# A change to a kernel

A Trainium2 kernel in raw Bass. Each change is traced through the code before it is run; then its result is given, and at the end why.

## The inputs

The reference program's inputs, by name, type and shape:

~~~text
L0_attn_x: float32 [16, 512, 128]
L0_attn_W_attn: float32 [384, 128]
L0_attn_W_proj: float32 [128, 128]
L0_ffn_router_w: float32 [128, 8]
L0_ffn_router_b: float32 [8]
L0_ffn_w1: float32 [8, 128, 512]
L0_ffn_b1: float32 [8, 512]
L0_ffn_w2: float32 [8, 512, 128]
L0_ffn_b2: float32 [8, 128]
L1_attn_in_proj_w: float32 [128, 256]
L1_attn_in_proj_b: float32 [256]
L1_attn_conv_w: float32 [128, 1, 3]
L1_attn_conv_b: float32 [128]
L1_attn_logit_a: float32 [128]
L1_attn_ssm_b: float32 [128]
L1_attn_ssm_c: float32 [128]
L1_attn_ssm_d: float32 [128]
L1_attn_out_proj_w: float32 [128, 128]
L1_attn_out_proj_b: float32 [128]
L1_attn_ln_w: float32 [128]
L1_attn_ln_b: float32 [128]
L1_ffn_gate_w: float32 [8, 128]
L1_ffn_rms_w: float32 [128]
L1_ffn_W1: float32 [8, 352, 128]
L1_ffn_W2: float32 [8, 352, 128]
L1_ffn_W3: float32 [8, 128, 352]
~~~

## The kernel

This version passes the check below. Parts that the changes do not touch are left out, as marked.

~~~python
from contextlib import ExitStack
import numpy as np
import concourse.bass as bass
from concourse import mybir
F32 = mybir.dt.float32
BF16 = mybir.dt.bfloat16
F16 = mybir.dt.float16
I32 = mybir.dt.int32
ALU = mybir.AluOpType
ACT = mybir.ActivationFunctionType
AX = mybir.AxisListType.X
P = 128
C = 128
T = 512
NB = 16
TT = T // P
# ... lines 17 to 24 left out
W = [T - P * j for j in range(TT)]
E = 8
KTOP = 256
BITS = 30
DE = 352
FC = [128, 128, 96]
YP = C + E
def attention(nc, x_all, ident, x_in, w_attnT, qkv_scr, max_scr, y_scr, c_ident, c_identb, c_maskq, c_maskk, c_rows, nb=NB):
    with ExitStack() as ctx:
        def sb(name, shape, dt):
            return ctx.enter_context(nc.sbuf_tensor(name, shape, dt))
        def sem(name):
            return ctx.enter_context(nc.semaphore(name))
# ... lines 38 to 52 left out
        zeros = sb("zeros", [P, T], F32)
# ... lines 54 to 88 left out
        s_ex = sem("exp_done")
        s_pv = sem("pv_done")
        s_yc = sem("y_copied")
# ... lines 92 to 125 left out
        block = ctx.enter_context(nc.Block())
        @block.sync
        def _(sp):
# ... lines 129 to 137 left out
            def place(n, b):
# ... lines 139 to 183 left out
        def _(pool):
# ... lines 185 to 209 left out
        def _(pe):
# ... lines 211 to 291 left out
        def _(dve):
# ... lines 293 to 361 left out
        def _(act):
# ... lines 363 to 384 left out
            def step(n, b, st, last):
                u = G * b + st - 2
                if there(u):
                    if there(u - 2):
                        act.wait_ge(s_pv, u - 1)
                    for k in range(EN):
# ... lines 391 to 393 left out
                        if j < 2:
                            src, dst = bank[:, :, 0:W[j]], pr[:, h0:h0 + 2, :]
                        elif j == 2:
                            src, dst = bank[:], pr[:].rearrange("p (a h) q -> p a (h q)", a=2)
                        else:
                            src, dst = bank[:, 0], pr[:].rearrange("p h q -> p (h q)")
# ... lines 400 to 438 left out
    def run(self, dve, src, s, b, eps=EPS):
# ... lines 440 to 466 left out
def project(nc, x_all, y_scr, rec_scr, w_projT, xbuf, rw, rb, tab, sctab, sc, ident, nb):
    nt = nb * TT
    nd = nb * H * T // P
    with ExitStack() as ctx:
        sb = lambda name, shape, dt: ctx.enter_context(nc.sbuf_tensor("pj_" + name, shape, dt))
        sem = lambda name: ctx.enter_context(nc.semaphore("pj_" + name))
# ... lines 473 to 488 left out
        s_w, s_sum, s_inv, s_rw, s_y, s_pr, s_x1, s_chain, s_rs, s_x1st, s_set, s_xn, s_tr, s_xT, s_lr, s_lg, s_c, s_ex, s_sc = (
# ... lines 490 to 495 left out
        block = ctx.enter_context(nc.Block())
        some = lambda s, lo=0, hi=nb: not isinstance(s, int) or lo <= s < hi
        @block.sync
        def _(sp):
# ... lines 500 to 510 left out
            def load(n, b):
                one = bass.ds(b, 1)
                sp.dma_start(num[n][:], y_scr[one, 0:D].rearrange("b r h q -> (b r h) q")).then_inc(s_ld[n], 16)
                src = rec_scr[one].rearrange("b h q -> b (h q)")
# ... lines 515 to 530 left out
        def _(pool):
            pool.memset(mhalf[:], -0.5).then_inc(s_set, 1)
            pool.wait_ge(s_set, 1)
            def step(n, s):
                if some(s):
                    pool.wait_ge(s_ld[n], 16 * (s - n) + 32)
                    if some(s, 2):
                        pool.wait_ge(s_pr, s - 1)
                    pool.tensor_tensor(y[n][:], num[n][:], rec[n][:], ALU.mult).then_inc(s_y, 1)
                if some(s - 1):
                    pool.wait_ge(s_chain, Norm.OPS * s)
                    if some(s - 1, 1):
                        pool.wait_ge(s_xn, s - 1)
                    pool.tensor_tensor(rstd[:], nrm.veps[:], mhalf[:], ALU.pow).then_inc(s_rs, 1)
            lead_pairs(nb + 2, pool, step, 4)
        @block.tensor
        def _(pe):
# ... lines 548 to 571 left out
        def _(dve):
# ... lines 573 to 610 left out
        def _(act):
            def step(n, s):
                if some(s):
                    act.wait_ge(s_x1, s + 1)
                    act.dma_start(xbuf[:, bass.ds(TT * s, TT), :], x_all[:, bass.ds(TT * s, TT), :]).then_inc(s_x1st, 16)
                if some(s - 2):
                    act.wait_ge(s_tr, s - 1)
                    if some(s - 2, 2):
                        act.wait_ge(s_lr, s - 3)
                    act.activation(xT[n][:], psX[n][:], ACT.Copy).then_inc(s_xT, 1)
            lead_pairs(nb + 2, act, step, 4)
            act.wait_ge(s_c, 2)
            act.activation(ex[:], lg[:], ACT.Exp).then_inc(s_ex, 1)
            act.wait_ge(s_x1st, 16 * nb)
def choose(nc, sc, ident, cst, idx, nb):
    nt = nb * TT
    nj = nt * E // P
    BITS = 30
    with ExitStack() as ctx:
        sb = lambda name, shape, dt: ctx.enter_context(nc.sbuf_tensor("ch_" + name, shape, dt))
        sem = lambda name: ctx.enter_context(nc.semaphore("ch_" + name))
# ... lines 632 to 640 left out
        tri = sb("tri", [P, P], BF16)
        ones = sb("ones", [P, P], BF16)
        strict = sb("strict", [nt, nt], BF16)
        pwf = sb("pwf", [P, BITS], F32)
        pwi = sb("pwi", [P, BITS], I32)
        iota = sb("iota", [nt, KTOP], F32)
        tileno = sb("tileno", [nt, E], BF16)
# ... lines 648 to 661 left out
        oh = sb("oh", [nt, E, KTOP], BF16)
# ... lines 663 to 670 left out
        s_cst, s_tr, s_cp, s_cnt, s_tot, s_thr, s_thrT, s_masks, s_pre, s_sel, s_pin, s_pinc, s_off, s_oh, s_look, s_c = (
            sem(n) for n in ("consts", "turned", "scT_ready", "counted", "total", "thr_ready", "thr_turned", "masks",
                             "prefixes", "selected", "pin_ready", "pin_copied", "offsets", "onehots", "looked", "chain"))
        block = ctx.enter_context(nc.Block())
        @block.sync
        def _(sp):
            for dst, name in ((same, "c_same"), (tri, "c_tri"), (ones, "c_ones"), (strict, "c_strict"), (pwf, "c_pwf"),
                              (pwi, "c_pwi"), (iota, "c_iota"), (tileno, "c_tileno"), (slotno, "c_slotno")):
                sp.dma_start(dst[:], cst[name][0:dst.shape[0], 0:dst.shape[1]]).then_inc(s_cst, 16)
        @block.tensor
        def _(pe):
# ... lines 682 to 709 left out
        def _(dve):
            chain = [0]
# ... lines 712 to 771 left out
def expert_choice(nc, idx, tab, sctab, w1, b1, w2, b2, xbuf, ident, nb):
    nt = nb * TT
    FT = 4
    with ExitStack() as ctx:
        sb = lambda name, shape, dt: ctx.enter_context(nc.sbuf_tensor("ec_" + name, shape, dt))
        sem = lambda name: ctx.enter_context(nc.semaphore("ec_" + name))
        xg = sb("xg", [P, 2 * E, C], F32)
        gg = sb("gg", [P, 2 * E * E], F32)
        w1s = [sb(f"w1s{i}", [P, FT * P], F32) for i in range(2)]
        w2s = [sb(f"w2s{i}", [P, FT, C], F32) for i in range(2)]
# ... lines 782 to 790 left out
        s_b, s_tr, s_xT, s_h, s_hT, s_o, s_t, s_ctr, s_sc = (sem(n) for n in (
            "biases", "turned", "xT_ready", "h_ready", "hT_ready", "o_ready", "tmp_ready",
            "contrib", "scattered"))
        s_w = [sem(f"weights{n}") for n in range(2)]
        s_xg = [sem(f"rows_gathered{e}") for e in range(3)]
        s_gg = [sem(f"gates_gathered{e}") for e in range(3)]
        block = ctx.enter_context(nc.Block())
# ... lines 798 to 801 left out
        def _(pool):
            def gather(e):
                offs = [bass.IndirectOffsetOnAxis(ap=idx[:, k:k + 1], axis=0) for k in (2 * e, 2 * e + 1)]
                for k, off in zip((2 * e, 2 * e + 1), offs):
                    pool.indirect_dma_start(xg[:, k, :], None, tabr, off).then_inc(s_xg[e % 3], 16)
                for k, off in zip((2 * e, 2 * e + 1), offs):
                    pool.indirect_dma_start(gg[:, E * k:E * k + E], None, sctr, off).then_inc(s_gg[e % 3], 16)
            gather(0)
            gather(1)
            for e in range(E):
                if e + 2 < E:
                    gather(e + 2)
                pool.wait_ge(s_ctr, e + 1)
                if e:
                    pool.wait_ge(s_sc, 32 * e)
                for k in (2 * e, 2 * e + 1):
                    off = bass.IndirectOffsetOnAxis(ap=idx[:, k:k + 1], axis=0)
                    pool.indirect_dma_start(xr, off, ctr[:, k, :], None, compute_op=ALU.add).then_inc(s_sc, 16)
            pool.wait_ge(s_sc, 32 * E)
        @block.sync
        def _(sp):
            sp.dma_start(b1s[:], b1).then_inc(s_b, 16)
            sp.dma_start(b2s[:], b2.partition_broadcast(P)).then_inc(s_b, 16)
            def load(n, e):
                sp.dma_start(w1s[n][:], w1[bass.ds(e, 1)].rearrange("e c f -> (e c) f")).then_inc(s_w[n], 16)
                sp.dma_start(w2s[n][:], w2[bass.ds(e, 1)].rearrange("e f t c -> (e f) t c")).then_inc(s_w[n], 16)
            load(0, 0)
            load(1, 1)
            with sp.Fori(0, E // 2 - 1) as i:
                for n in range(2):
                    sp.wait_ge(s_o, 2 * i + n + 1)
                    load(n, 2 * i + n + 2)
        @block.tensor
        def _(pe):
            def body(n, e, last):
                pe.wait_ge(s_xg[e % 3], 32 * (e // 3 + 1))
                pe.wait_ge(s_xT, e)
                for h in range(2):
                    i = pe.transpose(psX[n][:, P * h:P * h + P], xg[:, bass.ds(2 * e + h, 1), :].rearrange("p a c -> p (a c)"), ident[:])
                i.then_inc(s_tr, 1)
                pe.wait_ge(s_xT, e + 1)
                pe.wait_ge(s_w[n], 32 * (half(e, n) + 1))
                pe.wait_ge(s_hT, e)
                for f in range(FT):
                    i = pe.matmul(psH[n][:, f // 2, 2 * P * (f % 2):2 * P * (f % 2) + 2 * P], w1s[n][:, P * f:P * f + P], xT[n][:],
                                  start=True, stop=True)
                i.then_inc(s_h, 1)
                pe.wait_ge(s_hT, e + 1)
                pe.wait_ge(s_ctr, e)
                for h in range(2):
                    for f in range(FT):
                        i = pe.matmul(psO[n][:, h], hT[n][:, f, P * h:P * h + P], w2s[n][:, f], start=(f == 0), stop=(f == FT - 1))
                i.then_inc(s_o, 1)
            for e in range(E):
                body(e % 2, e, e == E - 1)
        @block.scalar
        def _(act):
            act.wait_ge(s_b, 32)
            def body(n, e, last):
                act.wait_ge(s_tr, e + 1)
                act.activation(xT[n][:], psX[n][:], ACT.Copy).then_inc(s_xT, 1)
                act.wait_ge(s_h, e + 1)
                for f in range(FT):
                    i = act.activation(hT[n][:, f], psH[n][:, f // 2, 2 * P * (f % 2):2 * P * (f % 2) + 2 * P], ACT.Relu,
                                       bias=b1s[:, bass.ds(e, 1), f:f + 1].rearrange("p a b -> p (a b)"))
                i.then_inc(s_hT, 1)
            for e in range(E):
                body(e % 2, e, e == E - 1)
        @block.vector
        def _(dve):
            dve.wait_ge(s_b, 32)
            def body(n, e, last):
                dve.wait_ge(s_o, e + 1)
                dve.wait_ge(s_ctr, e)
                for h in range(2):
                    i = dve.tensor_tensor(tmp[:, h], psO[n][:, h], b2s[:, bass.ds(e, 1), :].rearrange("p a c -> p (a c)"), ALU.add)
                i.then_inc(s_t, 1)
                dve.wait_ge(s_gg[e % 3], 32 * (e // 3 + 1))
                dve.wait_ge(s_t, e + 1)
                for h in range(2):
                    i = dve.tensor_scalar(ctr[:, bass.ds(2 * e + h, 1), :].rearrange("p a c -> p (a c)"), tmp[:, h],
                                          gg[:, bass.ds((2 * E + 1) * e + E * h, 1)], None, ALU.mult)
                i.then_inc(s_ctr, 1)
            for e in range(E):
                body(e % 2, e, e == E - 1)
def skewed(eng, nb, fn):
# ... lines 888 to 891 left out
        for n in range(2):
            fn(2 * i + n + 2, n)
    for s in (nb, nb + 1):
# ... lines 895 to 901 stand in the diff
        two = lambda name, shape, dt=F32: [sb(f"{name}{i}", shape, dt) for i in range(2)]
        win_s = sb("win", [P, 2 * C], F32)
        wout_s = sb("wout", [P, C], F32)
        prm_s = sb("prm", [P, 10], F32)
        col = lambda k: prm_s[:, k:k + 1]
        BU, BV, W0, W1, W2, CB, LA, SB, SC, SD = range(10)
        rows_s = sb("rows", [P, 3, TT, C], F32)
# ... lines 909 to 921 left out
        ps = lambda n: ctx.enter_context(nc.psum_tensor("mx_" + n, [P, T], F32))
        psX = ps("psX")
        psU = [ps("psU0"), ps("psU1")]
# ... lines 925 to 934 stand in the diff
        def _(sp):
            for dst, src in ((win_s[:], win), (wout_s[:], wout), (prm_s[:], prm)):
                sp.dma_start(dst, src).then_inc(s_w, 16)
            for k in range(3):
                for t in range(TT):
                    sp.dma_start(rows_s[:, k, t], rows[k:k + 1].partition_broadcast(P)).then_inc(s_w, 16)
            def load(n, b):
                sp.dma_start(x_all[:, bass.ds(TT * b, TT), :], xbuf[:, bass.ds(TT * b, TT), :]).then_inc(s_ld[n], 16)
            for n in range(2):
                load(n, n)
            with sp.Fori(0, nb // 2 - 1) as i:
# ... lines 946 to 951 stand in the diff
            for n in range(2):
                pool.memset(vs[n][:], 0.0).then_inc(s_set, 1)
            pool.wait_ge(s_set, 3)
            pool.wait_ge(s_w, 16 * 15)
            def step(s, n):
# ... lines 957 to 961 left out
                if live(s - 2, nb):
                    b = s - 2
                    pool.wait_ge(s_n2, Norm.OPS * b + 8)
                    pool.wait_ge(s_hn, b)
                    pool.tensor_tensor(rs2[:], nr2.veps[:], mhalf[:], ALU.pow).then_inc(s_r2, 1)
                if live(s - 2, nb):
                    b = s - 2
                    pool.wait_ge(s_x3, b)
                    pool.tensor_tensor(t2[n][:], x_all[:, bass.ds(TT * b, TT), :], rows_s[:, 2], ALU.add).then_inc(s_t2, 1)
                    pool.wait_ge(s_hn, b + 1)
                    pool.tensor_tensor(t1[n][:], hn[n][:], rows_s[:, 1], ALU.mult).then_inc(s_t1, 1)
                if live(s, nb):
                    pool.wait_ge(s_xn, s + 1)
                    pool.wait_ge(s_h, s - 1) if not isinstance(s, int) or s >= 2 else None
# ... lines 976 to 978 left out
        def _(pe):
            pe.wait_ge(s_w, 16 * 15)
            def step(s, n):
                m = 1 - n
                if live(s, nb):
                    pe.wait_ge(s_xn, s + 1)
                    pe.wait_ge(s_xT, s)
                    for t in range(TT):
                        i = pe.transpose(psX[:, P * t:P * t + P], xn[n][:, t], ident[:])
                    i.then_inc(s_tr, 1)
                if live(s - 1, nb):
                    b = s - 1
                    pe.wait_ge(s_z, b + 1)
                    pe.wait_ge(s_h, b - 1) if not isinstance(b, int) or b >= 2 else None
# ... lines 993 to 995 left out
                if live(s, nb):
                    pe.wait_ge(s_xT, s + 1)
                    pe.wait_ge(s_vs, s - 1) if not isinstance(s, int) or s >= 2 else None
                    pe.matmul(psV[n][:], win_s[:, C:2 * C], xT[n][:], start=True, stop=True).then_inc(s_v, 1)
# ... lines 1000 to 1003 left out
        def _(act):
            act.wait_ge(s_w, 16 * 15)
# ... lines 1006 to 1027 left out
        def _(dve):
# ... lines 1029 to 1036 left out
            def step(s, n):
# ... lines 1038 to 1042 left out
                if live(s - 2, nb):
# ... lines 1044 to 1047 left out
                    dve.tensor_tensor(ho[n][:], psO[n][:].rearrange("p (t c) -> p t c", t=TT), xo[n][:], ALU.add).then_inc(s_h, 1)
                    dve.wait_ge(s_h, b + 1)
                    nr2.run(dve, lambda t: ho[n][:, t], s_n2, b)
                if live(s - 1, nb):
                    b = s - 1
                    dve.wait_ge(s_c0, b + 1)
                    dve.wait_ge(s_c, 3 * b)
                    dve.scalar_tensor_tensor(out=c0[m][:], in0=vs[m][:, 0:T], scalar=col(W0), in1=c0[m][:], op0=ALU.mult, op1=ALU.add)\
                       .then_inc(s_c, 1)
                    dve.wait_ge(s_c, 3 * b + 1)
                    dve.wait_ge(s_dv, b)
                    dve.scalar_tensor_tensor(out=vl[m][:], in0=vs[m][:, 2:T + 2], scalar=col(W2), in1=c0[m][:], op0=ALU.mult, op1=ALU.add)\
                       .then_inc(s_c, 1)
                    dve.wait_ge(s_c, 3 * b + 2)
                    dve.wait_ge(s_ys, b)
                    dve.tensor_tensor_scan(hs[m][:], decayb[:], vl[m][:], 0.0, ALU.mult, ALU.add).then_inc(s_c, 1)
                    dve.wait_ge(s_c, 3 * b + 3)
                    dve.wait_ge(s_dv, b + 1)
                    dve.scalar_tensor_tensor(out=hs[m][:], in0=hs[m][:], scalar=bc[:, 0:1], in1=dv[m][:], op0=ALU.mult, op1=ALU.add)\
                       .then_inc(s_y, 1)
                if live(s - 2, nb):
                    b = s - 2
                    dve.wait_ge(s_r2, b + 1)
                    dve.wait_ge(s_t1, b)
                    for t in range(TT):
                        i = dve.tensor_scalar(hn[n][:, t], ho[n][:, t], nr2.mean[:, t:t + 1], rs2[:, t:t + 1], ALU.subtract, ALU.mult)
                    i.then_inc(s_hn, 1)
                if live(s, nb):
                    dve.wait_ge(s_r1, s + 1)
                    dve.wait_ge(s_tr, s - 1) if not isinstance(s, int) or s >= 2 else None
                    dve.wait_ge(s_xo, s - 1) if not isinstance(s, int) or s >= 2 else None
                    for t in range(TT):
                        i = dve.tensor_scalar(xn[n][:, t], x_all[:, bass.ds(TT * s + t, 1), :].rearrange("p a c -> p (a c)"),
# ... lines 1081 to 1088 left out
                       .then_inc(s_z, 1)
                if live(s - 2, nb):
                    b = s - 2
                    dve.wait_ge(s_t1, b + 1)
# ... lines 1093 to 1106 stand in the diff
        y = [sb(f"y{i}", [P, TT, C], F32) for i in range(2)]
        rows = sb("rows", [P, nt, YP], F32)
        acc_a, acc_b = (sb(n, [P, nt], F32) for n in ("acc_a", "acc_b"))
        yT = [sb(f"yT{i}", [P, T], F32) for i in range(2)]
        zeros = sb("zeros", [P, YP], F32)
        lg = sb("lg", [P, nt, E], F32)
        oh = [sb(f"oh{i}", [P, nt, E], F32) for i in range(2)]
        pen = sb("pen", [P, nt, E], F32)
        top = [sb(f"top{i}", [P, nt], F32) for i in range(2)]
# ... lines 1116 to 1129 stand in the diff
            outp = out[0:nt * P].rearrange("(p t) c -> p t c", p=P)
            q = nt // 4
            for k in range(4):
                sp.wait_ge(s_base, k + 1)
# ... lines 1134 to 1140 stand in the diff
            pool.memset(zeros[:], 0.0).then_inc(s_set, 1)
            pool.wait_ge(s_set, 2)
            pool.wait_ge(s_c, 6)
            pool.tensor_tensor(rstd[:], veps[:], mhalf[:], ALU.pow).then_inc(s_p, 1)
            pool.wait_ge(s_c, 9)
            pool.tensor_tensor(r2[:], b_[:], mhalf[:], ALU.pow).then_inc(s_p, 1)
            def keep(n, b):
                pool.wait_ge(s_y, b + 1)
                pool.tensor_tensor(rows[:, bass.ds(TT * b, TT), 0:C], y[n][:], zeros[:, 0:C].unsqueeze(1).to_broadcast([P, TT, C]),
                                   ALU.add).then_inc(s_kept, 1)
            lead_pairs(nb, pool, keep)
        @block.vector
        def _(dve):
            chain = [0]
            def link(ins):
                chain[0] += 1
                ins.then_inc(s_c, 1)
                dve.wait_ge(s_c, chain[0])
            for t in range(nt):
                i = dve.bn_stats(stats[:, t], x_all[:, t])
# ... lines 1161 to 1168 left out
            link(dve.tensor_scalar(veps[:], var[:], 1.0 / C, EPS, ALU.mult, ALU.add))
            dve.wait_ge(s_p, 1)
            dve.tensor_scalar(acc_a[:], rstd[:], 1.0, None, ALU.add)
            link(dve.tensor_tensor(a_[:], var[:], rstd[:], ALU.mult))
# ... lines 1173 to 1179 stand in the diff
            dve.wait_ge(s_p, 2)
            link(dve.tensor_tensor(ry[:], rstd[:], r2[:], ALU.mult))
            base = chain[0]
            def make(n, b, used):
                if used is not None:
                    dve.wait_ge(s_tr, used)
                    dve.wait_ge(s_kept, used)
                for t in range(TT):
                    k = TT * b + t
                    i = dve.tensor_scalar(y[n][:, t], x_all[:, bass.ds(k, 1), :].rearrange("p a c -> p (a c)"),
                                          mean[:, bass.ds(k, 1)], ry[:, bass.ds(k, 1)], ALU.subtract, ALU.mult)
                i.then_inc(s_y, 1)
            def keep(n, b):
                dve.wait_ge(s_lr, b + 1)
                dve.tensor_copy(lg[:, bass.ds(TT * b, TT), :], psL[n][:]).then_inc(s_lg, 1)
# ... lines 1195 to 1200 left out
            dve.wait_ge(s_lg, nb)
            for k in range(4):
                for t in range(nt // 4 * k, nt // 4 * (k + 1)):
                    i = dve.tensor_scalar(x_all[:, t], x_all[:, t], acc_a[:, t:t + 1], acc_b[:, t:t + 1], ALU.mult, ALU.add)
                i.then_inc(s_base, 1)
# ... lines 1206 to 1214 left out
            dve.wait_ge(s_ex, 1)
# ... lines 1216 to 1222 left out
            dve.wait_ge(s_kept, nb)
            dve.tensor_tensor(rows[:, :, C:YP], oh[0][:], oh[1][:], ALU.add).then_inc(s_wf, 1)
        @block.tensor
        def _(pe):
            pe.wait_ge(s_set, 3)
            def turn(n, b):
                for t in range(TT):
                    k = pe.transpose(psX[n][:, P * t:P * t + P], y[n][:, t], ident[:])
                k.then_inc(s_tr, 1)
            def logits(n, b):
                for t in range(TT):
                    k = pe.matmul(psL[n][:, t], yT[n][:, P * t:P * t + P], gws[:], start=True, stop=True)
                k.then_inc(s_lr, 1)
            def step(n, s):
                if not isinstance(s, int) or s >= 2:
                    pe.wait_ge(s_yT, s - 1)
                    if not isinstance(s, int) or s >= 4:
                        pe.wait_ge(s_lg, s - 3)
                    logits(n, s - 2)
                if not isinstance(s, int) or s < nb:
                    pe.wait_ge(s_y, s + 1)
                    turn(n, s)
            lead_pairs(nb + 2, pe, step, 4)
        @block.scalar
        def _(act):
            def copy(n, b):
                act.wait_ge(s_tr, b + 1)
                if not isinstance(b, int) or b >= 2:
                    act.wait_ge(s_lr, b - 1)
                act.activation(yT[n][:], psX[n][:], ACT.Copy).then_inc(s_yT, 1)
# ... lines 1253 to 1270 stand in the diff
        cnt, tiles, last, start, onesf = (sb(n, [P, E]) for n in ("cnt", "tiles", "last", "start", "onesf"))
        full = sb("full", [P, E, nt])
        cmp = sb("cmp", [P, ntl, E])
        prod = sb("prod", [P, ntl, E])
        ef, rel, o = (sb(n, [P, ntl]) for n in ("ef", "rel", "o"))
# ... lines 1276 to 1290 stand in the diff
            i.then_inc(s_pre, 1)
            pe.wait_ge(s_pin, 1)
            pe.matmul(psO[0:nt, 0:E], strict[:], pin[:, :, P - 1], start=True, stop=True).then_inc(s_off, 1)
        @block.vector
        def _(dve):
            chain = [0]
            def link(ins):
                chain[0] += 1
                ins.then_inc(s_c, 1)
# ... lines 1300 to 1306 stand in the diff
            link(dve.tensor_reduce(cnt[:], psA[:, 0:nt * E].rearrange("p (t e) -> p e t", e=E), AX, ALU.add))
            link(dve.tensor_scalar(cnt[:], cnt[:], 1.0 / P, None, ALU.mult))
            link(dve.tensor_tensor(full[:], iota[:, 0:nt].unsqueeze(1).to_broadcast([P, E, nt]),
# ... lines 1310 to 1313 left out
            tno = iota[:, 0:ntl].unsqueeze(2).to_broadcast([P, ntl, E])
# ... lines 1315 to 1318 left out
            dve.tensor_copy(emap[:], ef[:])
            link(dve.tensor_tensor(cmp[:], row(iota[:, 0:E]), ef[:].unsqueeze(2).to_broadcast([P, ntl, E]), ALU.is_equal))
            link(dve.tensor_tensor(prod[:], cmp[:], row(start), ALU.mult))
            link(sum_e(rel[:], prod[:]))
            link(dve.tensor_tensor(rel[:], iota[:, 0:ntl], rel[:], ALU.subtract))
            dve.tensor_scalar(slot[:], rel[:], float(P), jcol[:, 0:1], ALU.mult, ALU.add)
            link(dve.tensor_scalar(o[:], rel[:], float(P), None, ALU.mult))
            dve.wait_ge(s_off, 1)
            dve.tensor_copy(pex[:], psO[0:nt, 0:E])
            dve.wait_ge(s_pin, 1)
            link(dve.tensor_tensor(pinc[:], psO[0:nt, 0:E], pin[:, :, P - 1], ALU.add))
            for dst, src in ((first, pex), (past, pinc)):
                link(dve.tensor_tensor(prod[0:nt], cmp[0:nt], row(src, nt), ALU.mult))
                link(sum_e(dst[:], prod[0:nt]))
                link(dve.tensor_tensor(dst[:], dst[:], o[0:nt], ALU.subtract))
            link(dve.tensor_tensor(rank[:], pin[:], pex[:].unsqueeze(2).to_broadcast([nt, E, P]), ALU.add))
            link(dve.tensor_copy(ghl[:, 0, :, 0:P], rank[:]))
# ... lines 1336 to 1350 stand in the diff
        carried, waited = sb("carried", [P, 1]), [sb(f"waited{i}", [P, 1]) for i in range(4)]
        place = [sb(f"place{i}", [P, 1]) for i in range(2)]
        pad = [sb(f"pad{i}", [P, 1]) for i in range(2)]
        rowf = [sb(f"rowf{i}", [P, 1]) for i in range(2)]
        idx = [sb(f"idx{i}", [P, 1], I32) for i in range(8)]
        xg = [sb(f"xg{i}", [P, YP]) for i in range(4)]
        w = [sb(f"w{i}", [P, 1]) for i in range(2)]
        xT = [sb(f"xT{i}", [P, P]) for i in range(2)]
        up = [sb(f"up{i}", [P, DE]) for i in range(2)]
        h = [sb(f"h{i}", [P, DE]) for i in range(2)]
        hT = [sb(f"hT{i}", [P, len(FC), P]) for i in range(2)]
        y = [sb(f"y{i}", [P, C]) for i in range(2)]
        ps = lambda n: ctx.enter_context(nc.psum_tensor("ex_" + n, [P, 512], F32))
# ... lines 1364 to 1371 stand in the diff
        block = ctx.enter_context(nc.Block())
        LOOK = 4
        GATH = 3
        def steps(eng, fn, before, after_, unroll=8):
# ... lines 1376 to 1382 left out
                fn(s, s % unroll)
        def has(t):
            return not isinstance(t, int) or 0 <= t < ntl
# ... lines 1386 to 1405 stand in the diff
                wait(dve, s_rk, t + 1)
                dve.tensor_scalar(junk[:], psI[:, 0:P], slot[:, bass.ds(t, 1)], 0.0, ALU.is_le, ALU.add, accum_out=place[n][:])\
                    .then_inc(s_pl, 1)
                wait(dve, s_pl, 3 * t + 1)
                dve.scalar_tensor_tensor(out=pad[n][:], in0=place[n][:], scalar=float(P), in1=jcol[:, 0:1], op0=ALU.is_ge, op1=ALU.mult)\
                   .then_inc(s_pl, 1)
                dve.scalar_tensor_tensor(out=rowf[n][:], in0=place[n][:], scalar=float(nt), in1=psI[:, P:P + 1], op0=ALU.mult,
                                         op1=ALU.add).then_inc(s_pl, 1)
                wait(dve, s_pl, 3 * t + 3)
                dve.tensor_tensor(idx[k % 8][:], rowf[n][:], pad[n][:], ALU.add).then_inc(s_id, 1)
            def step(s, k):
                if has(s):
                    n = k % 2
                    wait(dve, s_g, s + 1)
                    wait(dve, s_s, 2 * s + 2)
                    dve.scalar_tensor_tensor(out=h[n][:], in0=psG[n][:, 0:DE], scalar=w[n][:, 0:1], in1=up[n][:], op0=ALU.mult,
                                             op1=ALU.mult).then_inc(s_h, 1)
                if has(s + LOOK):
                    index(s + LOOK, k + LOOK)
                if has(s + LOOK + 1):
                    onehot(s + LOOK + 1, k + LOOK + 1)
                if has(s - 1):
                    m = (k - 1) % 2
                    wait(dve, s_y, s)
                    wait(dve, s_sc, 16 * (s - 2))
                    dve.tensor_copy(y[m][:], psY[:, 0:C]).then_inc(s_yc, 1)
            steps(dve, step, LOOK + 1, 1)
        @block.gpsimd
        def _(pool):
            pool.memset(carried[:], 0.0).then_inc(s_carry, 4)
            pool.wait_ge(s_carry, 4)
            def carry(s, n):
                if not isinstance(s, int):
                    pool.wait_ge(s_carry, 2 * (s - 8) + n // 2 + 1)
                    pool.tensor_tensor(waited[n][:], carried[:], carried[:], ALU.add).then_inc(s_carry, 1)
            def gather(t, k):
                wait(pool, s_id, t + 1)
                carry(t - GATH, k % 2)
                pool.indirect_dma_start(xg[k % 4][:], None, ytab, bass.IndirectOffsetOnAxis(ap=idx[k % 8][:], axis=0))\
                    .then_inc(s_gt[k % 4], 16)
            def step(s, k):
                if has(s + GATH):
                    gather(s + GATH, k + GATH)
                if has(s - 1):
                    wait(pool, s_yc, s)
                    wait(pool, s_sc, 16 * (s - 1))
                    carry(s, 2 + k % 2)
                    pool.indirect_dma_start(out, bass.IndirectOffsetOnAxis(ap=idx[(k - 1) % 8][:], axis=0), y[(k - 1) % 2][:],
                                            None, compute_op=ALU.add).then_inc(s_sc, 16)
            steps(pool, step, GATH, 1)
# ... lines 1456 to 1462 stand in the diff
            def flat(a):
                return a.rearrange("p a c -> p (a c)")
            def turn(t, k):
                n = k % 4
                wait(pe, s_gt[n], 4 * (t - n) + 16)
                pe.transpose(psX[:, 0:P], xg[n][:, 0:C], ident[:]).then_inc(s_x, 1)
            def step(s, k):
                if has(s - 1):
                    m = (k - 1) % 2
                    wait(pe, s_h, s)
                    for f, wd in enumerate(FC):
                        i = pe.transpose(psH[0:wd, P * f:P * f + P], h[m][:, P * f:P * f + wd], ident[:])
                    i.then_inc(s_ht, 1)
                if has(s):
                    n = k % 2
                    e = number(k)
                    wait(pe, s_xT, s + 1)
                    pe.matmul(psU[n][:, 0:DE], xT[n][:], flat(w1s[:, e, :]), start=True, stop=True).then_inc(s_g2, 1)
                    pe.matmul(psG[n][:, 0:DE], xT[n][:], flat(w2s[:, e, :]), start=True, stop=True).then_inc(s_g, 1)
                if has(s + LOOK):
# ... lines 1483 to 1485 left out
                    wait(pe, s_oh, t + 1)
                    for a in range(2):
                        i = pe.matmul(psI[:, 0:P + 1], oh[(k + LOOK) % 2][:], flat(ghl[:, a, e, :]), start=(a == 0), stop=(a == 1))
                    i.then_inc(s_rk, 1)
                if has(s + 1):
                    turn(s + 1, k + 1)
                if has(s - 1):
                    m = (k - 1) % 2
                    e = number(k - 1)
                    wait(pe, s_hc, s)
                    wait(pe, s_yc, s - 1)
                    for f, wd in enumerate(FC):
                        i = pe.matmul(psY[:, 0:C], hT[m][0:wd, f], flat(w3s[0:wd, f, e, :]), start=(f == 0), stop=(f == len(FC) - 1))
                    i.then_inc(s_y, 1)
            steps(pe, step, LOOK, 1)
        @block.scalar
        def _(act):
            def step(s, k):
                if has(s - 1):
                    m = (k - 1) % 2
                    wait(act, s_ht, s)
                    act.activation(hT[m][:, 0:2].rearrange("p a c -> p (a c)"), psH[:, 0:2 * P], ACT.Copy)
                    act.activation(hT[m][0:FC[2], 2], psH[0:FC[2], 2 * P:3 * P], ACT.Copy).then_inc(s_hc, 1)
                if has(s):
                    n = k % 2
                    wait(act, s_g2, s + 1)
                    act.activation(up[n][:], psU[n][:, 0:DE], ACT.Silu).then_inc(s_s, 1)
                    e = bass.ds(act.value_load(emap[0:1, bass.ds(s, 1)], min_val=0, max_val=E - 1) + C, 1)
                    act.activation(w[n][:], xg[k % 4][:, e], ACT.Copy).then_inc(s_s, 1)
                if has(s + 1):
                    m = (k + 1) % 2
                    wait(act, s_x, s + 2)
                    act.activation(xT[m][:], psX[:, 0:P], ACT.Copy).then_inc(s_xT, 1)
            steps(act, step, 1, 1)
def two_blocks_kernel(nc, x, wattnT, wprojT, rw, rb, w1, b1, w2, b2, win, wout, prm, rows, gwT, rmsw, W1T, W2T, W3T, cst, out):
    nb = NB
    nt = nb * TT
    def dram(name, shape, dt=F32):
        return nc.dram_tensor(name, shape, dt).ap()
# ... lines 1525 to 1528 left out
    x_scr = dram("x_scr", [P, nt, C])
    norm_tab = dram("norm_tab", [P, nt, C])
    score_tab = dram("score_tab", [P, nt, E])
    expert_tab = dram("expert_tab", [nt * P + P, YP])
    with ExitStack() as keep:
        def sb(ctx, name, shape, dt=F32):
            return ctx.enter_context(nc.sbuf_tensor(name, shape, dt))
        x_all = sb(keep, "x_all", [P, nt, C])
        ident = sb(keep, "ident", [P, P])
        with ExitStack() as ctx:
            scores = sb(ctx, "sc", [P, nt, E])
            idx = sb(ctx, "idx", [P, 2 * E], I32)
            attention(nc, x_all, ident, x, wattnT, qkv_scr, max_scr, y_scr, cst["c_ident"], cst["c_identb"],
                      cst["c_maskq"], cst["c_maskk"], cst["c_rows"], nb)
# ... lines 1543 to 1563 stand in the diff
    below = np.where(i[None, :] > i[:, None], np.float32(-1e30), np.float32(0))
    start = 2.0 ** (-2.0 ** (-(np.log2(H) - 3)))
    slopes = np.array([start * start ** k for k in range(H)], dtype=np.float32).astype(np.float64)
    rows, rest = [], slopes[:, None] * (np.arange(T) - T / 2)
    for _ in range(3):
        part = rest.astype(np.float32).astype(bf16)
        rows.append(part)
        rest = rest - part.astype(np.float64)
    rows += [np.ones((H, T), bf16)] * 3 + [-np.ones((H, T), bf16)] * 2
    bits = np.arange(BITS - 1, -1, -1)
    return dict(
        c_ident=np.eye(P, dtype=np.float32), c_identb=np.eye(P, dtype=np.float32).astype(bf16),
        c_maskq=wide(below[:, None], (P, HG, P), bf16), c_maskk=wide(below.T[:, None], (P, HG, P), bf16),
        c_rows=np.stack(rows).reshape(8, H * T),
        c_same=(i[:, None] % E == i[None, :] % E).astype(np.float16),
        c_tri=(i[:, None] <= i[None, :]).astype(bf16), c_ones=np.ones((P, P), bf16),
        c_strict=(i[:, None] < i[None, :]).astype(bf16),
        c_pwf=wide(2.0 ** bits, (P, BITS), np.float32), c_pwi=wide((2 ** bits) // 2, (P, BITS), np.int32),
        c_iota=wide(np.arange(float(KTOP)), (P, KTOP), np.float32), c_tileno=wide(i[:, None], (P, E), bf16),
        c_slotno=wide(i[:, None] + 128.0 * (np.arange(2 * E) % 2)[None], (P, 2 * E), np.float32),
        c_iotae=wide(np.arange(float(E)), (P, nt, E), np.float32))
def layout(a):
    nt = NB * TT
# ... lines 1587 to 1589 left out
    return dict(
# ... lines 1591 to 1594 left out
        win=c["L1_attn_in_proj_w"], wout=c["L1_attn_out_proj_w"],
        prm=np.stack([c["L1_attn_in_proj_b"][:C], c["L1_attn_in_proj_b"][C:], *c["L1_attn_conv_w"][:, 0].T,
                      c["L1_attn_conv_b"], c["L1_attn_logit_a"], c["L1_attn_ssm_b"], c["L1_attn_ssm_c"],
                      c["L1_attn_ssm_d"]], 1),
        rows=np.stack([c["L1_attn_out_proj_b"], c["L1_attn_ln_w"], c["L1_attn_ln_b"]]),
        gwT=c["L1_ffn_gate_w"].T, rmsw=c["L1_ffn_rms_w"].reshape(P, 1), W1T=c["L1_ffn_W1"].transpose(2, 0, 1),
        W2T=c["L1_ffn_W2"].transpose(2, 0, 1), W3T=c["L1_ffn_W3"].transpose(2, 0, 1))
def kernel(**inputs):
    import concourse.bacc as _bacc
    from concourse.bass_utils import run_bass_kernel_spmd as _run
    nt = NB * TT
    nc = _bacc.Bacc("TRN2", target_bir_lowering=False, num_devices=1)
    host = {**layout(inputs), **constants(nt, mybir.dt.np(BF16))}
    arrays, args, cst = {}, {}, {}
# ... lines 1609 to 1617 left out
    two_blocks_kernel(nc, cst=cst, out=out, **args)
    r = _run(nc, [arrays], core_ids=[0])
    return r.results[0]["out"][0:nt * P].reshape(P, nt, C).transpose(1, 0, 2).reshape(NB, T, C)
~~~

## The check

Each version is built for the chip and then run in the instruction-level simulator with its race detector on. The run must end, and the outputs must be finite and agree with the reference within bounds. A version can fail by a data race, a semaphore race, a deadlock, NaN or inf, wrong values, a read of memory that it has not written, or a refusal by the build. The simulator fills memory that was never written with NaN and refuses most reads of bytes that still belong to an earlier tile.

## Change 1, to the kernel above

~~~diff
--- before.py
+++ after.py
@@ -895,7 +895,7 @@
         fn(s, s % 2)
 def live(b, nb):
     return not isinstance(b, int) or 0 <= b < nb
-def mixer(nc, x_all, xbuf, ident, win, wout, prm, rows, nb):
+def mixer(nc, x_all, xbuf, ident, win, wout, prm, rows, loads, nb):
     with ExitStack() as ctx:
         sb = lambda name, shape, dt: ctx.enter_context(nc.sbuf_tensor("mx_" + name, shape, dt))
         sem = lambda name: ctx.enter_context(nc.semaphore("mx_" + name))
@@ -925,10 +925,10 @@
         psV = [ps("psV0"), ps("psV1")]
         psO = [ps("psO0"), ps("psO1")]
         s_w, s_ea, s_set, s_n1, s_n2, s_r1, s_r2, s_xn, s_tr, s_xT, s_uv, s_vs, s_c0, s_c, s_dv, s_y, s_ys, s_z, s_o, s_xo, \
-            s_h, s_hn, s_t1, s_t2, s_x3, s_pre, s_v = (sem(n) for n in (
+            s_h, s_hn, s_t1, s_t2, s_x3, s_pre, s_v, s_ahead = (sem(n) for n in (
                 "weights", "exp_a", "set", "stat1", "stat2", "rstd1", "rstd2", "xn_ready", "turned", "xT_ready", "uv_ready",
                 "v_ready", "conv0", "conv", "dv_ready", "y_ready", "silu_y", "z_ready", "out_ready", "xo_ready", "h_ready",
-                "hn_ready", "t1_ready", "t2_ready", "x3_ready", "prepared", "v_product"))
+                "hn_ready", "t1_ready", "t2_ready", "x3_ready", "prepared", "v_product", "loaded_ahead"))
         s_ld = [sem(f"loaded{n}") for n in range(2)]
         block = ctx.enter_context(nc.Block())
         @block.sync
@@ -946,6 +946,9 @@
                 for n in range(2):
                     sp.wait_ge(s_n1, Norm.OPS * (2 * i + n + 1))
                     load(n, 2 * i + n + 2)
+            for dst, src in loads:
+                sp.dma_start(dst, src).then_inc(s_ahead, 16)
+            sp.wait_ge(s_ahead, 16 * len(loads))
         @block.gpsimd
         def _(pool):
             pool.memset(mhalf[:], -0.5).then_inc(s_set, 1)
@@ -1093,14 +1096,25 @@
                     dve.wait_ge(s_t2, b + 1)
                     dve.tensor_tensor(x_all[:, bass.ds(TT * b, TT), :], t1[n][:], t2[n][:], ALU.add).then_inc(s_x3, 1)
             skewed(dve, nb, step)
-def gate(nc, x_all, ident, gate_wT, rms_w, w1t, w2t, c_iotae, w1s, w2s, mask, ytab, out, nb):
+OUT_DMAS = 7
+def ahead_loads(nc, ctx, nb, gwT, rmsw, W1T, W2T, W3T, cst):
+    nt = nb * TT
+    shapes = dict(gate_w=([P, E], F32), rms_w=([P, 1], F32), iotae=([P, nt, E], F32), w1s=([P, E, DE], F32),
+                  w2s=([P, E, DE], F32), w3s=([P, len(FC), E, C], F32), tri=([P, P], BF16), ones=([P, P], BF16),
+                  strict=([nt, nt], BF16), iota=([P, 2 * P], F32), tileno=([nt, E], BF16), jcol=([P, 2 * E], F32))
+    a = {name: ctx.enter_context(nc.sbuf_tensor("ah_" + name, shape, dt)) for name, (shape, dt) in shapes.items()}
+    loads = [(a["gate_w"][:], gwT), (a["rms_w"][:], rmsw), (a["iotae"][:], cst["c_iotae"][:, 0:nt]), (a["w1s"][:], W1T),
+             (a["w2s"][:], W2T), (a["tri"][:], cst["c_tri"]), (a["ones"][:], cst["c_ones"]),
+             (a["strict"][:], cst["c_strict"][0:nt, 0:nt]), (a["iota"][:], cst["c_iota"]),
+             (a["tileno"][:], cst["c_tileno"][0:nt]), (a["jcol"][:], cst["c_slotno"])]
+    loads += [(a["w3s"][0:w, f], W3T[P * f:P * f + w]) for f, w in enumerate(FC)]
+    return a, loads
+def gate(nc, x_all, ident, ahead, mask, ytab, s_out, out, nb):
     nt = nb * TT
     with ExitStack() as ctx:
         sb = lambda name, shape, dt: ctx.enter_context(nc.sbuf_tensor("gt_" + name, shape, dt))
         sem = lambda name: ctx.enter_context(nc.semaphore("gt_" + name))
-        gws = sb("gws", [P, E], F32)
-        rmsw = sb("rmsw", [P, 1], F32)
-        iotae = sb("iotae", [P, nt, E], F32)
+        gws, rmsw, iotae, w1s, w2s = (ahead[n] for n in ("gate_w", "rms_w", "iotae", "w1s", "w2s"))
         stats = sb("stats", [P, nt, 6], F32)
         a_, b_, mean, var, veps, rstd, rm, r2, ry, mhalf = (sb(n, [P, nt], F32) for n in (
             "a", "b", "mean", "var", "veps", "rstd", "rm", "r2", "ry", "mhalf"))
@@ -1116,14 +1130,12 @@
         low, d, ex, wa, wb = (sb(n, [P, nt], F32) for n in ("low", "d", "ex", "wa", "wb"))
         psX = [ctx.enter_context(nc.psum_tensor(f"gt_psX{i}", [P, T], F32)) for i in range(2)]
         psL = [ctx.enter_context(nc.psum_tensor(f"gt_psL{i}", [P, TT, E], F32)) for i in range(2)]
-        s_w, s_set, s_c, s_p, s_y, s_tr, s_yT, s_lr, s_lg, s_base, s_kept, s_ex, s_wf, s_out = (sem(n) for n in (
-            "weights", "set", "chain", "powers", "y_ready", "turned", "yT_ready", "logits_ready", "logits_kept",
-            "base_ready", "rows_kept", "exp_ready", "weights_full", "stored"))
+        s_set, s_c, s_p, s_y, s_tr, s_yT, s_lr, s_lg, s_base, s_kept, s_ex, s_wf = (sem(n) for n in (
+            "set", "chain", "powers", "y_ready", "turned", "yT_ready", "logits_ready", "logits_kept",
+            "base_ready", "rows_kept", "exp_ready", "weights_full"))
         block = ctx.enter_context(nc.Block())
         @block.sync
         def _(sp):
-            for dst, src in ((gws[:], gate_wT), (rmsw[:], rms_w), (iotae[:], c_iotae[:, 0:nt]), (w1s[:], w1t), (w2s[:], w2t)):
-                sp.dma_start(dst, src).then_inc(s_w, 16)
             sp.wait_ge(s_set, 2)
             sp.dma_start(ytab[nt * P:], zeros[:]).then_inc(s_out, 16)
             sp.dma_start(out[nt * P:], zeros[:, 0:C]).then_inc(s_out, 16)
@@ -1134,7 +1146,6 @@
                 sp.dma_start(outp[:, q * k:q * k + q], x_all[:, q * k:q * k + q]).then_inc(s_out, 16)
             sp.wait_ge(s_wf, 1)
             sp.dma_start(ytab[0:nt * P].rearrange("(p t) c -> p t c", p=P), rows[:]).then_inc(s_out, 16)
-            sp.wait_ge(s_out, 16 * 7)
         @block.gpsimd
         def _(pool):
             pool.memset(mhalf[:], -0.5).then_inc(s_set, 1)
@@ -1173,7 +1184,6 @@
             dve.scalar_tensor_tensor(out=acc_b[:], in0=mean[:], scalar=-1.0, in1=rstd[:], op0=ALU.mult, op1=ALU.mult)
             link(dve.tensor_tensor(a_[:], a_[:], rstd[:], ALU.mult))
             link(dve.tensor_scalar(b_[:], a_[:], 1.0 / C, 1e-6, ALU.mult, ALU.add))
-            dve.wait_ge(s_w, 16 * 5)
             dve.tensor_scalar(gws[:], gws[:], rmsw[:, 0:1], None, ALU.mult)
             dve.tensor_scalar(w1s[:], w1s[:], rmsw[:, 0:1], None, ALU.mult)
             dve.tensor_scalar(w2s[:], w2s[:], rmsw[:, 0:1], None, ALU.mult).then_inc(s_set, 1)
@@ -1253,18 +1263,13 @@
             lead_pairs(nb, act, copy)
             act.wait_ge(s_c, 9 + 1 + 5 + 1 + 5 + 1)
             act.activation(ex[:], d[:], ACT.Exp).then_inc(s_ex, 1)
-def dispatch(nc, mask, c_tri, c_ones, c_strict, c_iota, c_tileno, c_slotno, ghl, first, past, slot, emap, nb):
+def dispatch(nc, mask, ahead, s_out, ghl, first, past, slot, emap, nb):
     nt = nb * TT
     ntl = 2 * nt + E
     with ExitStack() as ctx:
         sb = lambda name, shape, dt=F32: ctx.enter_context(nc.sbuf_tensor("di_" + name, shape, dt))
         sem = lambda name: ctx.enter_context(nc.semaphore("di_" + name))
-        tri = sb("tri", [P, P], BF16)
-        ones = sb("ones", [P, P], BF16)
-        strict = sb("strict", [nt, nt], BF16)
-        iota = sb("iota", [P, 2 * P])
-        tileno = sb("tileno", [nt, E], BF16)
-        jcol = sb("jcol", [P, 2 * E])
+        tri, ones, strict, iota, tileno, jcol = (ahead[n] for n in ("tri", "ones", "strict", "iota", "tileno", "jcol"))
         pin = sb("pin", [nt, E, P], BF16)
         rank = sb("rank", [nt, E, P])
         pex, pinc = sb("pex", [nt, E]), sb("pinc", [nt, E])
@@ -1276,15 +1281,13 @@
         psA = ctx.enter_context(nc.psum_tensor("di_psA", [P, 512], F32))
         psL = ctx.enter_context(nc.psum_tensor("di_psL", [P, 2, 512], F32))
         psO = ctx.enter_context(nc.psum_tensor("di_psO", [P, 512], F32))
-        s_cst, s_pre, s_pin, s_off, s_c = (sem(n) for n in ("consts", "prefixes", "pin_ready", "offsets", "chain"))
+        s_pre, s_pin, s_off, s_c = (sem(n) for n in ("prefixes", "pin_ready", "offsets", "chain"))
         block = ctx.enter_context(nc.Block())
         @block.sync
         def _(sp):
-            for dst, src in ((tri, c_tri), (ones, c_ones), (strict, c_strict), (iota, c_iota), (tileno, c_tileno), (jcol, c_slotno)):
-                sp.dma_start(dst[:], src[0:dst.shape[0], 0:dst.shape[1]]).then_inc(s_cst, 16)
+            sp.wait_ge(s_out, 16 * OUT_DMAS)
         @block.tensor
         def _(pe):
-            pe.wait_ge(s_cst, 96)
             pe.matmul(psA[:, 0:nt * E], ones[:], mask[:].rearrange("p t e -> p (t e)"), start=True, stop=True)
             for e in range(E):
                 i = pe.matmul(psL[0:nt, e // 4, P * (e % 4):P * (e % 4) + P], mask[:, :, e], tri[:], start=True, stop=True)
@@ -1300,7 +1303,6 @@
                 dve.wait_ge(s_c, chain[0])
             def sum_e(dst, src):
                 return dve.tensor_reduce(dst, src, AX, ALU.add)
-            dve.wait_ge(s_cst, 96)
             dve.memset(onesf[:], 1.0)
             dve.wait_ge(s_pre, 1)
             dve.tensor_copy(pin[:], psL[0:nt, 0:2].rearrange("p a (e k) -> p (a e) k", e=4)).then_inc(s_pin, 1)
@@ -1336,15 +1338,14 @@
             dve.tensor_tensor(ghl[:, 1, :, 0:P], rank[:], ghl[:, 0, :, 0:P], ALU.subtract)
             dve.tensor_copy(ghl[:, 0, :, P], tileno[:])
             link(dve.memset(ghl[:, 1, :, P], 0.0))
-def experts(nc, ident, w1s, w2s, w3, c_iota, c_slotno, ghl, first, past, slot, emap, ytab, out, nb):
+def experts(nc, ident, ahead, ghl, first, past, slot, emap, ytab, out, nb):
     nt = nb * TT
     ntl = 2 * nt + E
     with ExitStack() as ctx:
         sb = lambda name, shape, dt=F32: ctx.enter_context(nc.sbuf_tensor("ex_" + name, shape, dt))
         sem = lambda name: ctx.enter_context(nc.semaphore("ex_" + name))
-        w3s = sb("w3s", [P, len(FC), E, C])
-        iota = sb("iota", [nt, P])
-        jcol = sb("jcol", [P, 2 * E])
+        w1s, w2s, w3s, jcol = (ahead[n] for n in ("w1s", "w2s", "w3s", "jcol"))
+        iota = ahead["iota"][0:nt, 0:P]
         after = [sb(f"after{i}", [nt, P], BF16) for i in range(2)]
         oh = [sb(f"oh{i}", [nt, P], BF16) for i in range(2)]
         junk = sb("junk", [P, P], BF16)
@@ -1364,8 +1365,8 @@
         psI, psX, psH, psY = ps("psI"), ps("psX"), ps("psH"), ps("psY")
         psU = [ps("psU0"), ps("psU1")]
         psG = [ps("psG0"), ps("psG1")]
-        s_cst, s_aft, s_oh, s_rk, s_pl, s_id, s_x, s_xT, s_g, s_s, s_w, s_h, s_ht, s_hc, s_y, s_yc, s_g2, s_carry = (sem(n) for n in (
-            "consts", "after", "onehot", "ranks", "place", "index", "turned", "xT_ready", "gate_ready", "silu",
+        s_aft, s_oh, s_rk, s_pl, s_id, s_x, s_xT, s_g, s_s, s_w, s_h, s_ht, s_hc, s_y, s_yc, s_g2, s_carry = (sem(n) for n in (
+            "after", "onehot", "ranks", "place", "index", "turned", "xT_ready", "gate_ready", "silu",
             "weight", "h_ready", "h_turned", "hT_ready", "down_ready", "y_ready", "up_ready", "zero_set"))
         s_gt = [sem(f"gathered{n}") for n in range(4)]
         s_sc = sem("scattered")
@@ -1386,20 +1387,13 @@
         def wait(eng, s, value, since=1):
             if not isinstance(value, int) or value >= since:
                 eng.wait_ge(s, value)
-        @block.sync
-        def _(sp):
-            for f, n in enumerate(FC):
-                sp.dma_start(w3s[0:n, f], w3[P * f:P * f + n]).then_inc(s_cst, 16)
-            sp.dma_start(iota[:], c_iota[0:nt, 0:P]).then_inc(s_cst, 16)
-            sp.dma_start(jcol[:], c_slotno).then_inc(s_cst, 16)
         @block.vector
         def _(dve):
-            dve.wait_ge(s_cst, 80)
             def onehot(t, k):
                 n = k % 2
-                dve.tensor_scalar(after[n][:], iota[:], first[:, bass.ds(t, 1)], None, ALU.is_ge).then_inc(s_aft, 1)
+                dve.tensor_scalar(after[n][:], iota, first[:, bass.ds(t, 1)], None, ALU.is_ge).then_inc(s_aft, 1)
                 wait(dve, s_aft, t + 1)
-                dve.scalar_tensor_tensor(out=oh[n][:], in0=iota[:], scalar=past[:, bass.ds(t, 1)], in1=after[n][:],
+                dve.scalar_tensor_tensor(out=oh[n][:], in0=iota, scalar=past[:, bass.ds(t, 1)], in1=after[n][:],
                                          op0=ALU.is_lt, op1=ALU.mult).then_inc(s_oh, 1)
             def index(t, k):
                 n = k % 2
@@ -1456,7 +1450,6 @@
             pool.wait_ge(s_sc, 16 * ntl)
         @block.tensor
         def _(pe):
-            pe.wait_ge(s_cst, 80)
             regs = [pe.alloc_register(f"expert{k}") for k in range(8)]
             def number(k):
                 return bass.ds(pe.snap(regs[k % 8], min_val=0, max_val=E - 1), 1)
@@ -1543,21 +1536,19 @@
             project(nc, x_all, y_scr, rec_scr, wprojT, x_scr, rw, rb, norm_tab, score_tab, scores, ident, nb)
             choose(nc, scores, ident, cst, idx, nb)
             expert_choice(nc, idx, norm_tab, score_tab, w1, b1, w2, b2, x_scr, ident, nb)
-            mixer(nc, x_all, x_scr, ident, win, wout, prm, rows, nb)
         with ExitStack() as ctx:
-            w1s = sb(ctx, "w1s", [P, E, DE])
-            w2s = sb(ctx, "w2s", [P, E, DE])
+            ahead, loads = ahead_loads(nc, ctx, nb, gwT, rmsw, W1T, W2T, W3T, cst)
+            mixer(nc, x_all, x_scr, ident, win, wout, prm, rows, loads, nb)
             mask = sb(ctx, "mask", [P, nt, E], BF16)
             ghl = sb(ctx, "ghl", [nt, 2, E, P + 1], BF16)
             first = sb(ctx, "first", [nt, 2 * nt + E])
             past = sb(ctx, "past", [nt, 2 * nt + E])
             slot = sb(ctx, "slot", [P, 2 * nt + E])
             emap = sb(ctx, "emap", [P, 2 * nt + E], I32)
-            gate(nc, x_all, ident, gwT, rmsw, W1T, W2T, cst["c_iotae"], w1s, w2s, mask, expert_tab, out, nb)
-            dispatch(nc, mask, cst["c_tri"], cst["c_ones"], cst["c_strict"], cst["c_iota"], cst["c_tileno"],
-                     cst["c_slotno"], ghl, first, past, slot, emap, nb)
-            experts(nc, ident, w1s, w2s, W3T, cst["c_iota"], cst["c_slotno"], ghl, first, past, slot, emap, expert_tab,
-                    out, nb)
+            with nc.semaphore("experts_ready") as s_out:
+                gate(nc, x_all, ident, ahead, mask, expert_tab, s_out, out, nb)
+                dispatch(nc, mask, ahead, s_out, ghl, first, past, slot, emap, nb)
+            experts(nc, ident, ahead, ghl, first, past, slot, emap, expert_tab, out, nb)
 def constants(nt, bf16):
     i = np.arange(P)
     wide = lambda a, shape, dt: np.ascontiguousarray(np.broadcast_to(a, shape)).astype(dt)
~~~

### Trace

1. The diff, hunk by hunk.
- `mixer` takes `loads`, gains semaphore `s_ahead`, and its sync engine issues every pair in `loads`, then waits `16 * len(loads)`.
- `ahead_loads` allocates twelve SBUF tensors `ah_*` and builds the load list; `OUT_DMAS = 7`.
- `gate` loses its own `gws`, `rmsw`, `iotae`, its `s_w`, its five loads, `dve.wait_ge(s_w, 16 * 5)` and the final `sp.wait_ge(s_out, 16 * 7)`. `s_out` becomes an argument.
- `dispatch` loses six constant tensors, their DMAs and both `s_cst` waits. Its sync engine now does only `sp.wait_ge(s_out, 16 * OUT_DMAS)`.
- `experts` loses `w3s`, `iota`, `jcol`, its sync block and both waits of 80. `iota` becomes a slice.
- The top level moves `mixer` into the second stack, after `ahead_loads`, and wraps `gate` and `dispatch` in the semaphore `experts_ready`.

2. Does the load count match? The list has 11 entries plus 3 for `enumerate(FC)`, so 14 DMAs and a wait of 224. All increments go to `s_ahead`, and the only wait is for the full sum, so a partial mix of completions cannot pass it. The wait stands inside the mixer's block, ahead of the gate's block.

3. Do shapes agree?
- `c_iota` is [128, 256], and `iota` is [P, 2 * P].
- `c_slotno` is [128, 16], and `jcol` is [P, 2 * E].
- `c_tileno[0:nt]` is [64, 8]; `strict` is 64 by 64, with nt = 64.
- `W3T` has 352 rows: 128 + 128 + 96. The slice `a["w3s"][0:w, f]` receives [w, 8, 128]. Rows 96 to 127 of chunk 2 stay unwritten, but the PE reads `w3s[0:wd, f, e, :]` with wd = 96.
- In `experts`, `iota` is already an access pattern of [64, 128], and both uses drop `[:]`. All match.

4. Do the new residents fit beside the mixer? Per partition: 32 + 4 + 2048 + 11264 + 11264 + 12288 + 256 + 256 + 128 + 1024 + 16 + 64 = 38644 bytes. `x_all` takes 64 * 128 * 4 = 32768. The mixer's tensor list is partly left out, so its total cannot be formed. Its visible ones are `rows_s` at 6144, weights near 1.5 KiB, and working tensors of about 2 KiB each. Nothing printed reaches the roughly 208 KiB that is usable.

5. Are the first reads of the preloaded data ordered? In `gate`, DVE reads and writes `gws`, `w1s`, `w2s`; their loads completed under the mixer's wait on `s_ahead`. The third increment of `s_set` comes from the scaling of `w2s`, and PE waits for `s_set` 3 before `logits` reads `gws`. In `dispatch`, `ones`, `tri` and `iota` also come from that completed batch. `w1s` and `w2s` are the same storage in `experts`, so the scaled weights carry through. The removed waits have this replacement.

6. Is 7 the right count for `s_out`? The zero rows of `ytab` are 1, the zero rows of `out` 2, the four quarters of `x_all` 3 to 6, `ytab[0:nt * P]` from `rows` 7. The sum is 112, equal to `16 * OUT_DMAS`. The semaphore stays allocated through `dispatch`. `experts` gathers from `ytab` and accumulates into `out` only after dispatch's block, so both DRAM tables are ordered.

7. What else did the removed `sp.wait_ge(s_out, 16 * 7)` hold? The sources of those DMAs are `zeros`, `x_all` and `rows`. `x_all` lives in `keep`, and neither `dispatch` nor `experts` shows a write to it. `rows` and `zeros`, however, are allocated in gate's own `with ExitStack() as ctx`. They are freed when `gate` returns, while the last transfer may still be reading. `dispatch` opens a fresh stack at the same base, right after `emap`. Do its tensors land on `rows`?

8. Gate's layout from that base, in bytes per partition: `stats` 64 * 6 * 4 = 1536; ten [P, nt] tensors 2560, to 4096; two `y` of 4 * 128 * 4 = 2048, to 8192; `rows` 64 * 136 * 4 = 34816, so 8192 to 43008.
Dispatch's layout: `pin` 8 * 128 * 2 = 2048; `rank` 4096, to 6144; `pex`, `pinc` 64, to 6208; `cnt`, `tiles`, `last`, `start`, `onesf` 160, to 6368; `full` 2048, to 8416; `cmp` with ntl = 136 takes 4352, to 12768; `prod` 4352, to 17120. With contiguous stack placement, `full` crosses into `rows`, and `cmp` and `prod` lie wholly inside it. Small padding moves these edges without removing the overlap.

9. Does anything order those writes after the DMA's read? Gate's sync engine issues DMA 7 after `s_wf` and then its block ends. The end of a block can synchronise the engines, but the DMA only reports through its semaphore: the Trainium skill's DMA page says that landing is known only from the full completion increment. The sole wait for 112 is now on `sp` in dispatch's block. DVE there waits on `s_pre`, `s_c`, `s_pin`, `s_off`, none of which `sp` increments. So DVE's write of `full` and then `cmp` is unordered with the read of `rows`.

10. Is the window real in time? The transfer is 128 * 34816 = 4456448 bytes, so at 436 GB/s over 10 µs plus the fixed cost. DVE reaches `full` after a few matmuls, one copy and a few small operations, only a few microseconds. The read is still in progress, and a race detector needs only the missing order.

11. Is a plainer fault met earlier? `experts` has no wait of 80 left for `w3s`, but step 2 covers it. No wait lacks its increments, so no deadlock shows. The waits on `s_ahead` and `s_out` are for full totals.

12. Weighing: the counts, shapes and preloads hold. The fault is the moved wait, which protects the DRAM tables for `experts` but not the source `rows` against dispatch's reuse of its SBUF. It holds on every schedule as a missing order, and corrupted expert rows would be only its consequence. The forecast is a data race between DMA 7's read of `rows` and DVE's writes of `full`, `cmp` or `prod`. The remaining doubt is the allocator's placement, which is not printed.

Verdict before the run: it fails with a data race (chance of passing: 14 in 100).

### Result

The version read memory that it had not written, or went out of bounds.

~~~text
RuntimeError: Attempt to read data for sbuf tensor gt_rows (id: 208) accessed memory that's potentially conflicting with
  - di_full (line 1270, 
~~~

## Trying a fix

Steps 7 to 9 found it: `gt_rows` (id 208) is DMA 7's source, and `di_full`, reported at line 1270 before the message is cut, is dispatch's `full`. The repair must keep `rows`, and likewise `zeros`, allocated until the wait on `s_out` in `dispatch`.

~~~diff
--- before.py
+++ after.py
@@ -1110,5 +1110,5 @@
     loads += [(a["w3s"][0:w, f], W3T[P * f:P * f + w]) for f, w in enumerate(FC)]
     return a, loads
-def gate(nc, x_all, ident, ahead, mask, ytab, s_out, out, nb):
+def gate(nc, x_all, ident, ahead, mask, ytab, s_out, rows, zeros, out, nb):
     nt = nb * TT
     with ExitStack() as ctx:
@@ -1120,8 +1120,6 @@
             "a", "b", "mean", "var", "veps", "rstd", "rm", "r2", "ry", "mhalf"))
         y = [sb(f"y{i}", [P, TT, C], F32) for i in range(2)]
-        rows = sb("rows", [P, nt, YP], F32)
         acc_a, acc_b = (sb(n, [P, nt], F32) for n in ("acc_a", "acc_b"))
         yT = [sb(f"yT{i}", [P, T], F32) for i in range(2)]
-        zeros = sb("zeros", [P, YP], F32)
         lg = sb("lg", [P, nt, E], F32)
         oh = [sb(f"oh{i}", [P, nt, E], F32) for i in range(2)]
@@ -1546,6 +1544,8 @@
             slot = sb(ctx, "slot", [P, 2 * nt + E])
             emap = sb(ctx, "emap", [P, 2 * nt + E], I32)
-            with nc.semaphore("experts_ready") as s_out:
-                gate(nc, x_all, ident, ahead, mask, expert_tab, s_out, out, nb)
+            with nc.semaphore("experts_ready") as s_out, ExitStack() as held:
+                out_rows = sb(held, "gt_rows", [P, nt, YP])
+                out_zeros = sb(held, "gt_zeros", [P, YP])
+                gate(nc, x_all, ident, ahead, mask, expert_tab, s_out, out_rows, out_zeros, out, nb)
                 dispatch(nc, mask, ahead, s_out, ghl, first, past, slot, emap, nb)
             experts(nc, ident, ahead, ghl, first, past, slot, emap, expert_tab, out, nb)
~~~

Both sources now outlive `dispatch`, whose sync engine waits for 112 before they are freed, so no dispatch tensor can land on them and the overlap is kept. Gate's total is unchanged; dispatch gains 34816 + 544 bytes per partition but needs less than gate did by its printed tensors. The remaining risk is a second fault hidden behind this one, for instance at the handover of `s_out` or in the preloads. Chance of passing: 86 in 100.

The patched version passed the check.

The run confirms that the held tensors remove the refusal. The patched version was not run on a chip. The patch cures the fault and keeps the overlap of the last stores with `dispatch`; it gives up 35360 bytes per partition there. Moving `rows` alone was not tested; contiguous placement would then put `zeros` at 12800 to 13344 from gate's base, inside the bytes of `prod`. The word "must" in the try is too strong: by the same reasoning, putting the wait for 112 back into `gate` would also remove the fault, but it would give up that overlap; this was not run.

## Why change 1 failed

The deciding rule is that no compute instruction that writes a later tensor may take the bytes of a DMA's source until the DMA's completion is known. The Trainium skill's DMA page adds that only the full completion increment shows this. Before the change, `sp.wait_ge(s_out, 16 * 7)` kept the gate's block open until all seven DMAs had landed. On a chip the DVE could overwrite rows still being read and send wrong data to `expert_tab`; not run.

The trace in hindsight. Steps 7 to 9 reached the real cause, and the overlap of `full` with `rows`, the seven DMAs and the total of 38644 bytes recount correctly.

The wrong step is 12, "The forecast is a data race". It took the missing order to be what gets reported and never weighed the other check. The check's text names, besides the data race, a refusal of reads by which tile the bytes belong to. The message shows such a refusal: the read of `gt_rows` is stopped because its bytes may conflict with those of `di_full`. Steps 7 and 8 already showed bytes shared by a freed tensor and a new one, so that refusal should have been weighed beside the race.

Step 12's doubt about placement is settled for `di_full` by the message. The patched version bears the cause out: it leaves the wait in `dispatch` and changes only how long the sources stay allocated and, with that, SBUF addresses in `gate` and `dispatch`.

To carry over. When a completion wait for a DMA moves out of the scope that owns its source or destination buffer, check which later tensors take those bytes and whether their writers wait for the DMA. If the overlap is between a freed tensor and a new one, weigh this simulator's refusal of the read beside the race report.
